# A change to a kernel

A Trainium2 kernel in Tile. Each change is traced through the code before it is run; then its result is given, and at the end why.

## The inputs

From the reference program:

~~~python
kernel_name = 'mk_adaln_ffn_d2_seqx_r8_12a081'
~~~

The reference program's inputs, by name, type and shape:

~~~text
x: float32 [8, 128, 512]
itok_B_2_6: int32 [8]
itok_B_0_23: int32 [8]
L0_cond_W_gate: float32 [1376, 512]
L0_cond_W_up: float32 [1376, 512]
L0_cond_W_down: float32 [512, 1376]
L0_cond_A_gate: float32 [1, 16, 16, 512]
L0_cond_B_gate: float32 [1, 16, 1376, 16]
L0_cond_A_up: float32 [1, 16, 16, 512]
L0_cond_B_up: float32 [1, 16, 1376, 16]
L0_cond_A_down: float32 [1, 16, 16, 1376]
L0_cond_B_down: float32 [1, 16, 512, 16]
L0_ffn_gate_w: float32 [1792, 512]
L0_ffn_gate_su: float32 [1792, 4]
L0_ffn_gate_sv: float32 [4, 512]
L0_ffn_up_w: float32 [1792, 512]
L0_ffn_up_su: float32 [1792, 4]
L0_ffn_up_sv: float32 [4, 512]
L0_ffn_down_w: float32 [512, 1792]
L0_ffn_down_su: float32 [512, 4]
L0_ffn_down_sv: float32 [4, 1792]
L1_cond_W: float32 [512, 512]
L1_cond_b: float32 [512]
L1_cond_lora_As: float32 [32, 512, 16]
L1_cond_lora_Bs: float32 [32, 16, 512]
L1_ffn_gate_q: int32 [1792, 512]
L1_ffn_gate_s: float32 [1792, 4]
L1_ffn_up_q: int32 [1792, 512]
L1_ffn_up_s: float32 [1792, 4]
L1_ffn_down_q: int32 [512, 1792]
L1_ffn_down_s: float32 [512, 14]
~~~

## The kernel

This version passes the check below. Parts that the changes do not touch are left out, as marked.

~~~python
from contextlib import ExitStack
import concourse.bass as bass
import concourse.tile as tile
from concourse import mybir
from concourse._compat import with_exitstack
F32 = mybir.dt.float32
F32R = mybir.dt.float32r
I32 = mybir.dt.int32
AF = mybir.ActivationFunctionType
ALU = mybir.AluOpType
P = 128
NB = 8
T = 1024
TB = 512
NTB = T // TB
G = 32
NG = P // G
TG = T // NG
H = 512
KC = H // P
R = 16
F0 = 1376
NF0 = 11
F0P = NF0 * P
FF = 1792
NF = FF // P
RS = 4
CA = 2 * KC + NF0
B_WIDTH = 2 * F0P + H
AHEAD = 3
QBUFS = 10
WARM = 2
NS = H + NF * P
LAG = 2
# ... lines 35 to 60 left out
):
    nc = tc.nc
    nc_mm = nc.tensor.matmul
    in_order = tc.keep_in_program_order
    def mm(*args, **kwargs):
        in_order(nc_mm(*args, **kwargs))
    def pool(stack, name: str, side: str, bufs: int = 1):
        return stack.enter_context(
            tc.tile_pool(name=name, side=side, bufs=bufs, reuse_waits="tile")
        )
    const = pool(ctx, "const", "left")
    left0, right0 = ExitStack(), ExitStack()
    wgu_pool = pool(left0, "wgu", "left", AHEAD + 2)
    wd_pool = pool(right0, "wd", "right", NF)
    f32_banks = ExitStack()
    psum = f32_banks.enter_context(
        tc.tile_pool(name="psum", bufs=8, space=bass.MemoryType.PSUM)
    )
    def bank(name: str):
        return psum.tile([P, TB], F32, tag="bank", name=name)
    scale_parts = const.tile([P, NS], F32R, tag="scale_parts", name="scale_parts")
# ... lines 82 to 84 left out
    for _ in range(WARM):
        mm(warm, zeros[:, :P], zeros, start=True, stop=True)
    def index_tile(which: str, engine, idx: bass.AP):
        a = const.tile([P, NB], I32, tag=f"a_{which}", name=f"a_{which}")
        in_order(engine.dma_start(out=a, in_=idx.to_broadcast([P, NB])))
        return a
    def row_index_tile(which: str, engine, idx_rows: bass.AP):
        b = const.tile([P, 1], I32, tag=f"b_{which}", name=f"b_{which}")
        in_order(engine.dma_start(out=b, in_=idx_rows))
        return b
    x = [const.tile([P, T], F32, tag=f"x{k}", name=f"x{k}") for k in range(KC)]
    def load_x(engine, k: int, tb: int):
        in_order(
            engine.dma_start(out=x[k][:, bass.ts(tb, TB)], in_=xT[:, k, bass.ts(tb, TB)])
        )
    load_x(nc.scalar, 0, 0)
    ia0 = index_tile("0", nc.scalar, idx0)
    partition = const.tile([P, NB], I32, tag="partition", name="partition")
    nc.gpsimd.iota(partition, pattern=[[0, NB]], base=0, channel_multiplier=1)
    batches = const.tile([P, NB], I32, tag="batches", name="batches")
    nc.gpsimd.iota(batches, pattern=[[1, NB]], base=0, channel_multiplier=0)
    def index(name: str, cols: int, dtype=I32):
        return const.tile([P, cols], dtype, tag=name, name=name)
    def bits(name: str, shift: int, mask: int, times: int, plus: int):
        to = index(name, 1)
        in_order(
            nc.vector.tensor_scalar(
                to, partition[:, 0:1], shift, mask, ALU.logical_shift_right, ALU.bitwise_and
            )
        )
        in_order(nc.vector.tensor_scalar(to, to, times, plus, ALU.mult, ALU.add))
        return to
    def rows_of(name: str, of, times: int, plus):
        to = index(name, of.shape[1])
        in_order(nc.vector.scalar_tensor_tensor(to, of, times, plus, op0=ALU.mult, op1=ALU.add))
        return to
# ... lines 121 to 131 left out
    is_batch = const.tile([P, 2, NB], F32, tag="is_batch", name="is_batch")
# ... lines 133 to 137 left out
    picked = const.tile([P, 2, NB], F32, tag="picked", name="picked")
# ... lines 139 to 153 left out
    row_batch = const.tile([P, 1], I32, tag="row_batch", name="row_batch")
    nc.vector.tensor_single_scalar(row_batch, partition[:, 0:1], R * (NB // NTB - 1), ALU.bitwise_and)
    def batch_mask(layer: int, scale: float):
        m = const.tile([P, NB // NTB], F32, tag=f"mask_{layer}", name=f"mask_{layer}")
        for i in range(NB // NTB):
            nc.vector.tensor_scalar(
                m[:, i : i + 1], row_batch, float(R * i), scale, ALU.is_equal, ALU.mult
            )
        return m
    mask0 = batch_mask(0, 0.5)
    mask1 = batch_mask(1, 2.0)
    pair_batch = const.tile([P, 1], I32, tag="pair_batch", name="pair_batch")
    nc.vector.tensor_single_scalar(pair_batch, partition[:, 0:1], G - R, ALU.bitwise_and)
    mask4 = const.tile([P, 2], F32, tag="mask4", name="mask4")
    for i in range(2):
        nc.vector.tensor_scalar(
            mask4[:, i : i + 1], pair_batch, float(R * i), 0.5, ALU.is_equal, ALU.mult
        )
    def gather_rows(to, table: bass.AP, rows):
        in_order(
            nc.gpsimd.indirect_dma_start(
                out=to, out_offset=None, in_=table,
                in_offset=bass.IndirectOffsetOnAxis(ap=rows, axis=0),
            )
        )
    class Adapters:
        def __init__(self, pool, raw_pool, name: str, table: bass.AP, rows, chunks: int):
            self.table, self.rows = table, rows
            self.raw = raw_pool.tile([P, NB, chunks * R], F32, tag=f"ga1_{name}", name=f"ga1_{name}")
            self.a = pool.tile([P, chunks, NB * R], F32, tag=f"ga_{name}", name=f"ga_{name}")
        def gather(self, batches):
            for b in batches:
                gather_rows(self.raw[:, b], self.table, self.rows[:, b : b + 1])
        def arrange(self, engine, batches: slice):
            to = self.a.rearrange("p c (b r) -> p b c r", r=R)
            of = self.raw.rearrange("p b (c r) -> p b c r", r=R)
            in_order(engine(to[:, batches], of[:, batches]))
    def gather_b(pool, name: str, table: bass.AP, rows, width: int):
        m = pool.tile([P, width], F32, tag=f"gb_{name}", name=f"gb_{name}")
        gather_rows(m, table, rows)
        return m
    def low_rank(pool, name: str, a, chunks, src, mask, ps=None):
        ps = bank(f"pt_{name}") if ps is None else ps
# ... lines 197 to 202 left out
        t = pool.tile([P, TB], F32, tag=f"t_{name}", name=f"t_{name}")
        for pair in range(2):
# ... lines 205 to 210 left out
        return t
    def expand(banks, b, columns, ts, fresh=(), more=(), go_on=()):
        for turn in range(len(banks)):
            for tb in range(NTB):
                i = (turn + tb) % len(banks)
                if banks[i][tb] is None:
                    continue
                rows = bass.ts(tb, P // NTB)
                mm(
                    banks[i][tb], b[rows, columns[i] : columns[i] + P], ts[i][rows, :],
                    start=(i, tb) in fresh, stop=(i, tb) not in more,
                    skip_group_check=(i, tb) in go_on,
                )
    def weight_forms(engine, a11, a12, a21, a22, s1, s2, s4, pinned=False):
        in_order(engine.tensor_tensor(s1, a21, a22, ALU.add))
        for to, x1, x2 in ((s2, s1, a11), (s4, a12, s2), (a21, a11, a21)):
            made = engine.tensor_tensor(to, x1, x2, ALU.subtract)
            if pinned:
                in_order(made)
    def token_forms(place, src, pinned: bool, then=None):
        first, second = (bass.ts(tb, TB) for tb in range(NTB))
        K2 = KC // 2
        b = {
            "11": [src[k][:, first] for k in range(K2)],
            "12": [src[k][:, second] for k in range(K2)],
            "21": [src[K2 + k][:, first] for k in range(K2)],
            "22": [src[K2 + k][:, second] for k in range(K2)],
        }
        for t, x1, x2 in (
            ("T3", "22", "12"), ("T1", "12", "11"), ("T2", "22", "T1"), ("T4", "21", "T2")
        ):
            b[t] = []
            for k in range(K2):
                to = place(t, k)
                made = nc.vector.tensor_tensor(to, b[x1][k], b[x2][k], ALU.subtract)
                if pinned:
                    in_order(made)
                b[t].append(to)
            if t == "T3" and then is not None:
                then(to)
        return b
    def own_tiles(pool, name: str):
        return lambda t, k: pool.tile([P, TB], F32, tag=f"{t}{k}", name=f"{t}_{name}{k}")
    def product(ps, a, b, start: bool, stop: bool, goes_on=False):
        for n, (w, src) in enumerate(zip(a, b)):
            mm(
                ps, w, src, start=start and n == 0, stop=stop and n == len(b) - 1,
                skip_group_check=goes_on,
            )
    ready = {}
    def load_c(f: int, after=None):
        wgu = wgu_pool.tile([P, 2, KC, P], F32, tag="wgu", name=f"wgu_c{f}")
        if after is not None:
            in_order(nc.vector.tensor_copy(wgu[:, 0, 0, 0:1], after[:, 0:1]))
        if f:
            in_order(nc.sync.dma_start(out=wgu, in_=c_gu[f]))
        wd = wd_pool.tile([P, H], F32, tag="wd", name=f"wd_c{f}")
        ready["c", f] = wgu, wd
    def load_c_down(f: int):
        in_order(nc.sync.dma_start(out=ready["c", f][1], in_=c_down[f]))
    def gate_up_forms(layer: str, f: int, engine):
        wgu, wd = ready[layer, f][:2]
        s = wgu_pool.tile([P, 3, KC // 2, P], F32, tag="s", name=f"s_{layer}{f}")
        k1, k2 = slice(0, KC // 2), slice(KC // 2, KC)
        g, u = wgu[:, 0], wgu[:, 1]
        weight_forms(engine, g[:, k1], g[:, k2], u[:, k1], u[:, k2], *(s[:, i] for i in range(3)))
        a = {
            1: g[:, k1], 2: g[:, k2], 7: u[:, k1], 4: u[:, k2],
            5: s[:, 0], 6: s[:, 1], 3: s[:, 2],
        }
        ready[layer, f] = {i: [w[:, k] for k in range(KC // 2)] for i, w in a.items()}, wd
    def finish_c(f: int):
        gate_up_forms("c", f, nc.vector if f < 3 else nc.gpsimd)
    which = const.tile([P, 2], I32, tag="which", name="which")
    keep = const.tile([P, 2, 2], F32, tag="keep", name="keep")
# ... lines 286 to 294 left out
    def scale_piece(pool, i: int):
        cols = slice(i * H, min((i + 1) * H, NS))
        n = cols.stop - cols.start
        raw = pool.tile([P, H], F32, tag="scale_raw", name=f"scale_raw_{i}")
# ... lines 299 to 312 left out
        def split():
            part, low = scale_parts[:, cols], raw[:, :n]
            in_order(nc.scalar.copy(part, low))
            in_order(nc.gpsimd.tensor_tensor(low, low, part.bitcast(F32), ALU.subtract))
            keep_hi, keep_lo = (keep[:, min(i, 1), j : j + 1] for j in range(2))
            in_order(nc.vector.tensor_scalar(part, part.bitcast(F32), keep_hi, None, ALU.mult))
            in_order(
                nc.vector.scalar_tensor_tensor(
                    part, low, keep_lo, part.bitcast(F32), op0=ALU.mult, op1=ALU.add
                )
            )
        return split
    def load_f(f: int):
        wgu = wgu_pool.tile([P, 2, KC, P], F32, tag="wgu", name=f"wgu_f{f}")
        in_order(nc.sync.dma_start(out=wgu, in_=f_gu[f]))
        wd = wd_pool.tile([P, H], F32, tag="wd", name=f"wd_f{f}")
        in_order(nc.sync.dma_start(out=wd, in_=f_down[f]))
        ready["f", f] = wgu, wd
    def finish_f(f: int):
        wgu, wd = ready["f", f]
        pw = [bank(f"pw_{f}_{s}") for s in range(3)]
        for k in range(KC):
            for s in range(3):
                rows, ks = slice(s * G, s * G + 4 * RS), bass.ts(k, P)
                sv, su = scale_parts[rows, ks], scale_parts[rows, H + f * P : H + (f + 1) * P]
                mm(pw[s][:, ks], *((su, sv) if s == 2 else (sv, su)), start=True, stop=True)
        for s in range(2):
            nc.vector.tensor_tensor(
                wgu[:, s].rearrange("p k f -> p (k f)"),
                wgu[:, s].rearrange("p k f -> p (k f)"), pw[s], ALU.mult,
            )
        nc.vector.tensor_tensor(wd, wd, pw[2], ALU.mult)
        gate_up_forms("f", f, nc.gpsimd)
    units = [("c", f) for f in range(NF0)] + [("f", f) for f in range(NF)]
    load = {"c": load_c, "f": load_f}
    finish = {"c": finish_c, "f": finish_f}
    def prepare(layer: str, f: int):
        n = units.index((layer, f))
        for ahead, do in ((AHEAD, load), (AHEAD - 1, finish)):
            if n + ahead < len(units):
                which, at = units[n + ahead]
                do[which](at)
    acts = {}
    def gate_up(
        act_pool, temps, layer: str, f: int, b, adapters=None, first=False, last=False, between=()
    ):
        a = ready[layer, f][0]
        mul = (nc.vector if last else nc.gpsimd).tensor_tensor
        def temp(what: str):
            return temps.tile([P, TB], F32, tag=what, name=f"{what}_{layer}{f}", bufs=2)
        def new(i: int):
            return bank(f"p{i}_{layer}{f}")
        act = [act_pool.tile([P, TB], F32, tag="act", name=f"act_{layer}{f}_{tb}") for tb in range(2)]
        add = nc.vector.tensor_tensor
        done = adapters is None
        p1, u, v = temp("p1"), temp("u"), temp("v")
        ps = {}
        def of(i: int, src: str, stop: bool = True):
            ps[i] = new(i)
            product(ps[i], a[i], b[src], True, stop)
            return ps[i]
        def onto(i: int, src: str, bank_of: int):
            product(ps[bank_of], a[i], b[src], False, done, True)
        nc.scalar.copy(p1, of(1, "11"))
# ... lines 377 to 393 left out
        for do in between[:1]:
            do()
        of(4, "T4", done)
        for do in between[1:]:
# ... lines 398 to 404 left out
        x4 = ps[4]
        def finish():
            if adapters is not None:
                x8 = new(8)
                adapters([[x2, x3], [x4, x8]], {(1, 1)}, () if first else {(0, 0), (0, 1)})
            if first:
                add(p1, x2, p1, ALU.add)
            nc.scalar.activation(p1, p1 if first else x2, AF.Silu)
            add(act[0], x4, v, ALU.add)
            mul(act[0], act[0], p1, ALU.mult)
            add(u, x3, u, ALU.add)
            nc.scalar.activation(u, u, AF.Silu)
            if adapters is not None:
                add(act[1], x8, act[1], ALU.add)
            mul(act[1], act[1], u, ALU.mult)
        for tb in range(NTB):
            acts[f, tb] = act[tb]
        return finish
    def down(pool, layer: str, n: int, to, plus: bool, hooks, adapters=None):
        pairs = n // 2
        K2 = KC // 2
        blocks = {"11": 0, "12": 1, "21": 2, "22": 3}
# ... lines 427 to 430 left out
        for j in range(pairs):
            wd = [ready[layer, 2 * j + i][1] for i in range(2)]
            s = pool.tile([P, 3, H // 2], F32, tag=f"ds{j}", name=f"ds_{layer}{j}")
            halves = [w[:, bass.ts(i, H // 2)] for i in range(2) for w in wd]
            weight_forms(nc.vector, *halves, *(s[:, i] for i in range(3)), True)
            for i, w in zip((1, 2, 7, 4, 5, 6, 3), (*halves, *(s[:, i] for i in range(3)))):
                a[i].append([w[:, bass.ts(m, P)] for m in range(K2)])
        def form(t: str, x1: str, x2: str, place):
            b[t] = []
            for j in range(pairs):
                out_ = place(j)
                in_order(nc.vector.tensor_tensor(out_, b[x1][j], b[x2][j], ALU.subtract))
                b[t].append(out_)
        def at(o: int, tb: int):
            return to[o][:, bass.ts(tb, TB)]
        banks = {}
        def sums(i: int, m: int, src: str, into=None, start=True, single=None, stop=True, goes_on=False):
            ps = banks[i, m] = bank(f"d{i}_{layer}{m}") if into is None else into
            alone = single is not None and n % 2
            product(ps, [w[m] for w in a[i]], b[src], start, stop and not alone, goes_on)
            if alone:
                leftover(ps, m, *single, False, stop, goes_on)
            return ps
        def leftover(ps, m: int, row: int, tb: int, start: bool, stop: bool, goes_on=False):
            wd = ready[layer, n - 1][1]
            mm(
                ps, wd[:, bass.ts(m + 2 * row, P)], acts[n - 1, tb], start=start, stop=stop,
                skip_group_check=goes_on,
            )
        def hook(i: int):
            if i in hooks:
                hooks[i]()
        def plus_bank(o: int, tb: int, ps):
            nc.vector.tensor_tensor(at(o, tb), ps, at(o, tb), ALU.add)
        def temp(what: str, m: int):
            return pool.tile([P, TB], F32, tag=f"{what}{m}", name=f"{what}_{layer}{m}")
# ... lines 467 to 469 left out
        form("T3", "22", "12", lambda j: pool.tile([P, TB], F32, tag=f"dt{j}", name=f"dt_{layer}{j}"))
        def moved(o: int, tb: int, ps):
            if plus:
                plus_bank(o, tb, ps)
            else:
                nc.scalar.copy(at(o, tb), ps)
# ... lines 476 to 516 left out
    with ExitStack() as c_layer:
        act_c = pool(c_layer, "act_c", "right", 2 * NF0)
        l0 = pool(c_layer, "l0", "right")
        xf, top = ExitStack(), ExitStack()
        x_forms = pool(xf, "x_forms", "left")
        temps = pool(top, "temps_c", "right")
        load_c(0)
        w0 = ready["c", 0][0]
        def load_w0(s: int, ks: slice):
            in_order(nc.sync.dma_start(out=w0[:, s, ks], in_=c_gu[0, :, s, ks]))
        load_w0(0, slice(0, KC // 2))
        load_x(nc.sync, 1, 0)
        load_x(nc.scalar, 2, 0)
        load_w0(0, slice(KC // 2, KC))
# ... lines 531 to 536 left out
        finish_c(0)
        def load_next(last):
            load_c(1, last)
            load_c(2)
        b_x = token_forms(own_tiles(x_forms, "x"), x, True, load_next)
# ... lines 542 to 545 left out
        b_rows4 = temps.tile([P, 2, F0P], F32, tag="b_rows4", name="b_rows4")
# ... lines 547 to 554 left out
        b0_down = l0.tile([P, H], F32, tag="b0_down", name="b0_down")
# ... lines 556 to 571 left out
        def rows4(tb: int, s: int):
            return bass.ts(NTB * tb + s, G)
        def gate_up_low_rank():
            ps = bank("pt_gu")
            for q2 in range(2):
                for k in range(KC):
                    for tb in range(NTB):
                        for s in range(2):
                            q = 2 * tb + q2
                            mm(
                                ps[rows4(tb, s), bass.ts(q2, TG)],
                                up_adapters.a[:, s * KC + k, bass.ts(q, G)], x[k][:, bass.ts(q, TG)],
                                start=(k == 0), stop=(k == KC - 1),
                            )
            t = temps.tile([P, TB], F32, tag="t_gu", name="t_gu")
            nc.vector.tensor_tensor(
                t.rearrange("p (q b s) -> p q b s", q=2, b=2),
                ps.rearrange("p (q b s) -> p q b s", q=2, b=2),
                mask4.unsqueeze(1).unsqueeze(3).to_broadcast([P, 2, 2, TG // 2]), ALU.mult,
            )
            t0.append(t)
        def gate_up_adapters(f: int):
            def add(banks, fresh, go_on):
                for q2 in range(2):
                    for tb in range(NTB):
                        for s in range(2):
                            rows = rows4(tb, s)
                            mm(
                                banks[s][tb][:, bass.ts(q2, TG)],
                                b_rows4[rows, q2, bass.ts(f, P)], t0[0][rows, bass.ts(q2, TG)],
                                start=(s, tb) in fresh, stop=(s, tb) in fresh or q2 == 1,
                                skip_group_check=(s, tb) in go_on,
                            )
            return add
        first_unit = None
        def first_low_rank():
            for half in range(2):
                up_adapters.arrange(nc.scalar.copy, slice(half * NB // 2, (half + 1) * NB // 2))
            gate_up_low_rank()
        for f in range(NF0):
            prepare("c", f)
# ... lines 613 to 625 left out
            if f == 8:
                down_adapters_a.arrange(nc.scalar.copy, slice(0, NB))
            finishing = gate_up(
                act_c, temps, "c", f, b_x, gate_up_adapters(f), f == 0, f == NF0 - 1,
                (first_low_rank, first_unit) if f == 1 else (),
            )
            if f:
# ... lines 633 to 638 left out
        h = [h_pool.tile([P, T], F32, tag=f"h{k}", name=f"h{k}") for k in range(KC)]
        td = []
        def down_low_rank():
            td.append(
                low_rank(
                    l0, "d", down_adapters_a.a, range(NF0),
                    lambda f, q: acts[f, q // 2][:, bass.ts(q % 2, TG)], mask0,
                )
            )
        def down_adapters(m: int, banks, **kinds):
            expand(banks, b0_down, [m * P, (m + 2) * P], [td[0], td[0]], **kinds)
        with ExitStack() as top:
            down(pool(top, "down_c", "right"), "c", NF0, h, False, {1: down_low_rank}, down_adapters)
    f_layer = ExitStack()
    act_f = pool(f_layer, "act_f", "right", 2 * NF)
    with ExitStack() as top:
        temps = pool(top, "temps_f", "right")
        b_h = token_forms(own_tiles(temps, "h"), h, False)
        for f in range(NF):
            prepare("f", f)
            gate_up(act_f, temps, "f", f, b_h, last=f == NF - 1)()
    left0.close()
    early = pool(ctx, "early", "left")
    one = early.tile([P, P], F32, tag="one", name="one")
    in_order(nc.gpsimd.memset(one, 1.0))
# ... lines 664 to 670 left out
    g_rows = early.tile([NF * 2 * KC, P], F32, tag="g_rows", name="g_rows")
    nc.sync.dma_start(out=g_rows, in_=s_gu.rearrange("f (c p) -> (f c) p", p=P))
    d_rows = early.tile([NF, KC, P], F32, tag="d_rows", name="d_rows")
    nc.sync.dma_start(out=d_rows, in_=s_down.rearrange("f (k p) -> f k p", p=P))
    sg = early.tile([P, NF, 2, KC], F32, tag="sg", name="sg")
    sd = early.tile([P, KC, NF], F32, tag="sd", name="sd")
    def turn_scales():
        ps = bank("scales")
        n = NF * 2 * KC
        mm(ps[:, :n], g_rows, one[:n, :n], start=True, stop=True)
        nc.vector.tensor_copy(sg.rearrange("p f s k -> p (f s k)"), ps[:, :n])
        ps = bank("scales_down")
        for o in range(KC):
            mm(ps[:, bass.ts(o, NF)], d_rows[:, o, :], one[:NF, :NF], start=True, stop=True)
        nc.vector.tensor_copy(sd.rearrange("p o f -> p (o f)"), ps[:, : KC * NF])
    lw = early.tile([P, KC, H], F32, tag="lw", name="lw")
    nc.sync.dma_start(out=lw, in_=l_w)
    lb = early.tile([P, KC], F32, tag="lb", name="lb")
    nc.sync.dma_start(out=lb, in_=l_b)
    b1 = gather_b(early, "1", l_bm, b1_rows, H)
# ... lines 691 to 693 left out
    l_forms = early.tile([P, 3, KC // 2, H // 2], F32, tag="l_forms", name="l_forms")
# ... lines 695 to 702 left out
    l1 = ctx.enter_context(tc.tile_pool(name="l1", side="right", bufs=1, reuse_waits="tile"))
    def load_q(f: int):
        wgu = l1.tile([P, 2, KC, P], F32R, tag="wgu_q", name=f"wgu_q{f}", bufs=QBUFS)
        nc.gpsimd.dma_start(out=wgu, in_=q_gu[f])
        wd = l1.tile([P, H], F32R, tag="wd_q", name=f"wd_q{f}", bufs=QBUFS)
        nc.gpsimd.dma_start(out=wd, in_=q_down[f])
        ready["q", f] = wgu, wd
# ... lines 710 to 712 left out
    parts = [
        [l1.tile([P, T], F32R, tag=f"{which}{k}", name=f"h_{which}{k}") for k in range(KC)]
        for which in ("hi", "lo")
# ... lines 716 to 719 left out
    def spare(tag: str, what: str):
        both = l1.tile([P, 2, TB], F32, tag=tag, name=what, bufs=2)
        return [both[:, i] for i in range(2)]
    l_tiles = {
        what: spare(tag, f"l_{what}")
        for what, tag in (
            ("T3", "sum00"), ("T1", "sum00"), ("T2", "sum02"), ("T4", "sum02"),
            ("c22", "sum10"), ("p1", "sum10"), ("u", "sil_q"), ("v", "sil_q"),
        )
    }
    b_x = token_forms(lambda t, k: l_tiles[t][k], x, True)
    banks = {}
    def l_sum(i: int, m: int, src: str, onto=None, stop=True):
        ps = banks[i, m] = bank(f"l{i}_{m}") if onto is None else banks[onto, m]
        product(
            ps, [l_of[i][:, k, bass.ts(m, P)] for k in range(KC // 2)], b_x[src],
            onto is None, stop, onto is not None,
        )
        return ps
    def l_finish(o: int, tb: int, of):
        hi, lo = (part[o][:, halves[tb]] for part in parts)
        plus = lb[:, o : o + 1]
        in_order(nc.scalar.activation(hi, of, AF.Identity, bias=plus))
        in_order(
            nc.vector.scalar_tensor_tensor(
                lo, of, plus, hi.bitcast(F32), op0=ALU.add, op1=ALU.subtract
            )
        )
    def l_added(to, ps, plus):
        in_order(nc.vector.tensor_tensor(to, ps, plus, ALU.add))
    p1, u, v, c22 = (l_tiles[what] for what in ("p1", "u", "v", "c22"))
    two = range(2)
# ... lines 752 to 788 left out
    pairs = in_pairs.enter_context(
        tc.tile_pool(name="pairs", bufs=4, space=bass.MemoryType.PSUM, reuse_waits="tile")
    )
    def pair(name: str):
        return pairs.tile([P, NTB, TB], F32, tag="pair", name=name)
    sums = {}
    def summed(ps, w, src, at):
        for n, part in enumerate(src):
            in_order(
                nc.tensor.matmul(ps, w, part[:, at], start=(n == 0), stop=(n == len(src) - 1))
            )
    def scaled(to, ps, scale, plus=None):
        if plus is None:
            in_order(nc.scalar.activation(to, ps, AF.Identity, scale=scale))
        else:
            in_order(
                nc.vector.scalar_tensor_tensor(
                    to, ps, scale, plus, op0=ALU.mult, op1=ALU.add
                )
            )
    def added(to, a, b, op):
        in_order(nc.gpsimd.tensor_tensor(to, a, b, op))
    def unit_tile(what: str, f: int, bufs: int, dtype=F32):
        return l1.tile([P, T], dtype, tag=what, name=f"{what}_{f}", bufs=bufs)
# ... lines 813 to 816 left out
        to = sums[f, s, k - k % 2 if s == 0 else 0][:, at]
        w, src = ready["q", f][0][:, s, k, :], [part[k] for part in parts]
# ... lines 819 to 827 left out
    def gate_added(f: int, at=whole):
        added(sums[f, 0, 0][:, at], sums[f, 0, 0][:, at], sums[f, 0, 2][:, at], ALU.add)
    def down_group(f: int, o: int, on_act=False, at=whole, into=None):
        w, src, scale = ready["q", f][1][:, bass.ts(o, P)], acts["q", f], sd[:, o, f : f + 1]
        if into is None:
# ... lines 833 to 839 left out
        to = x[o][:, at]
# ... lines 841 to 847 left out
    def y_added(f: int, o: int, at=whole):
        added(x[o][:, at], x[o][:, at], ys[f, o][:, at], ALU.add)
    def silu(f: int, at=whole):
        if ("sil", f) not in sums:
            sums["sil", f] = unit_tile("sil_q", f, 2)
        in_order(nc.scalar.activation(sums["sil", f][:, at], sums[f, 0, 0][:, at], AF.Silu))
    def gated_q(f: int, at=whole):
        if ("q", f) not in acts:
            acts["q", f] = [unit_tile(f"act_{w}", f, 3, F32R) for w in ("hi", "lo")]
        up = sums[f, 1, 0][:, at]
        added(up, up, sums["sil", f][:, at], ALU.mult)
    def first_bits(f: int, at=whole):
        in_order(nc.scalar.copy(acts["q", f][0][:, at], sums[f, 1, 0][:, at]))
    def rest(f: int, at=whole):
        hi, lo = acts["q", f]
        added(lo[:, at], sums[f, 1, 0][:, at], hi[:, at].bitcast(F32), ALU.subtract)
# ... lines 864 to 894 left out
    last = ctx.enter_context(
        tc.tile_pool(name="last", bufs=8, space=bass.MemoryType.PSUM, reuse_waits="tile")
    )
    def single(name: str):
        return last.tile([P, TB], F32, tag="bank", name=name)
    def down_half(f: int, o: int, tb: int, on_act: bool):
        down_group(f, o, on_act, halves[tb], single(f"d_q{f}_{o}_{tb}"))
    def down_halves(f: int, o: int, on_act: bool):
        for tb in range(NTB):
            down_half(f, o, tb, on_act)
    def y_halves_added(f: int, o: int):
        for at in halves:
            y_added(f, o, at)
    f = NF - 1
    def half_unit(s: int, k: int, tb: int):
        gate_or_up(f, s, k, halves[tb], single(f"gu{s}_q{f}_{tb}_{k}"))
    at = halves[0]
# ... lines 912 to 929 left out
    d, at = f - 1, halves[1]
# ... lines 931 to 949 left out
    down_halves(d, 2, False)
    def store(engine, o: int, tb: int):
        in_order(engine.dma_start(out=out[:, o, halves[tb]], in_=x[o][:, halves[tb]]))
    for o in (1, 0, 2, 3):
# ... lines 954 to 963 left out
def _layouts(inputs):
    import numpy as np
    a = {k: np.asarray(v) for k, v in inputs.items()}
    def padded(w, axis):
        grow = [(0, 0)] * w.ndim
        grow[axis] = (0, F0P - F0)
        return np.pad(w, grow)
    def gate_up(g, u):
        w = np.stack([g, u]).reshape(2, -1, P, KC, P)
        return w.transpose(1, 4, 0, 3, 2)
    def chunked_a(w):
        s, r, n = w.shape
        return w.reshape(s, r, n // P, P).transpose(0, 3, 2, 1)
# ... lines 977 to 1029 left out
def kernel(**inputs):
# ... lines 1031 to 1035 left out
    for name, v in _layouts(inputs).items():
        arrays[f"in_{name}_dram"] = v
        args.append(
            nc.dram_tensor(
# ... lines 1040 to 1042 left out
    args.append(nc.dram_tensor("out_0_dram", (P, KC, T), F32, kind="ExternalOutput").ap())
# ... lines 1044 to 1049 left out
~~~

## The check

Each version is built for the chip and then run in the instruction-level simulator with its race detector on. The run must end, and the outputs must be finite and agree with the reference within bounds. A version can fail by a data race, a semaphore race, a deadlock, NaN or inf, wrong values, a read of memory that it has not written, or a refusal by the build. The simulator fills memory that was never written with NaN and refuses most reads of bytes that still belong to an earlier tile. Tile gives a tile its slot at its first write; tiles of one tag take their slots in the order in which the code first writes them, while other ready work may be reordered; a deadlock over slots is found when the kernel is built.

## Change 1, to the kernel above

~~~diff
--- before.py
+++ after.py
@@ -70,7 +70,7 @@
         )
     const = pool(ctx, "const", "left")
     left0, right0 = ExitStack(), ExitStack()
-    wgu_pool = pool(left0, "wgu", "left", AHEAD + 2)
+    wgu_pool = pool(left0, "wgu", "left")
     wd_pool = pool(right0, "wd", "right", NF)
     f32_banks = ExitStack()
     psum = f32_banks.enter_context(
@@ -227,7 +227,7 @@
             made = engine.tensor_tensor(to, x1, x2, ALU.subtract)
             if pinned:
                 in_order(made)
-    def token_forms(place, src, pinned: bool, then=None):
+    def token_forms(place, src, pinned: bool, then=None, order=("T3", "T1", "T2", "T4")):
         first, second = (bass.ts(tb, TB) for tb in range(NTB))
         K2 = KC // 2
         b = {
@@ -236,9 +236,9 @@
             "21": [src[K2 + k][:, first] for k in range(K2)],
             "22": [src[K2 + k][:, second] for k in range(K2)],
         }
-        for t, x1, x2 in (
-            ("T3", "22", "12"), ("T1", "12", "11"), ("T2", "22", "T1"), ("T4", "21", "T2")
-        ):
+        operands = {"T3": ("22", "12"), "T1": ("12", "11"), "T2": ("22", "T1"), "T4": ("21", "T2")}
+        for t in order:
+            x1, x2 = operands[t]
             b[t] = []
             for k in range(K2):
                 to = place(t, k)
@@ -258,29 +258,47 @@
                 skip_group_check=goes_on,
             )
     ready = {}
+    def weights(layer: str, f: int):
+        if f % 2 == 0:
+            ready[layer, "raw", f // 2] = wgu_pool.tile(
+                [P, 2, 2 * KC, P], F32, tag="raw", name=f"raw_{layer}{f // 2}", bufs=3
+            )
+        return ready[layer, "raw", f // 2][:, f % 2]
+    def down_weights(layer: str, f: int):
+        ready[layer, "down", f] = wd_pool.tile([P, H], F32, tag="wd", name=f"wd_{layer}{f}")
+        return ready[layer, "down", f]
     def load_c(f: int, after=None):
-        wgu = wgu_pool.tile([P, 2, KC, P], F32, tag="wgu", name=f"wgu_c{f}")
+        w = weights("c", f)
         if after is not None:
-            in_order(nc.vector.tensor_copy(wgu[:, 0, 0, 0:1], after[:, 0:1]))
+            in_order(nc.vector.tensor_copy(w[:, 0, 0:1], after[:, 0:1]))
         if f:
-            in_order(nc.sync.dma_start(out=wgu, in_=c_gu[f]))
-        wd = wd_pool.tile([P, H], F32, tag="wd", name=f"wd_c{f}")
-        ready["c", f] = wgu, wd
+            in_order(nc.sync.dma_start(out=w, in_=c_gu[f].rearrange("p s k f -> p (s k) f")))
+        down_weights("c", f)
     def load_c_down(f: int):
-        in_order(nc.sync.dma_start(out=ready["c", f][1], in_=c_down[f]))
-    def gate_up_forms(layer: str, f: int, engine):
-        wgu, wd = ready[layer, f][:2]
-        s = wgu_pool.tile([P, 3, KC // 2, P], F32, tag="s", name=f"s_{layer}{f}")
-        k1, k2 = slice(0, KC // 2), slice(KC // 2, KC)
-        g, u = wgu[:, 0], wgu[:, 1]
-        weight_forms(engine, g[:, k1], g[:, k2], u[:, k1], u[:, k2], *(s[:, i] for i in range(3)))
-        a = {
-            1: g[:, k1], 2: g[:, k2], 7: u[:, k1], 4: u[:, k2],
-            5: s[:, 0], 6: s[:, 1], 3: s[:, 2],
-        }
-        ready[layer, f] = {i: [w[:, k] for k in range(KC // 2)] for i, w in a.items()}, wd
+        in_order(nc.sync.dma_start(out=ready["c", "down", f], in_=c_down[f]))
+    def block(w, i: int):
+        return w[:, 2 * i : 2 * i + 2] if len(w.shape) == 3 else w[:, :, 2 * i : 2 * i + 2]
+    def gate_up_forms(layer: str, units, engine, pinned=False):
+        n = units[0] // 2
+        if units[0] % 2 == 0:
+            ready[layer, "s", n] = wgu_pool.tile(
+                [P, 2, 6, P], F32, tag="s", name=f"s_{layer}{n}", bufs=2
+            )
+        raw, s = ready[layer, "raw", n], ready[layer, "s", n]
+        of = slice(0, 2) if len(units) == 2 else units[0] % 2
+        weight_forms(
+            engine, *(block(raw[:, of], i) for i in range(4)), *(block(s[:, of], i) for i in range(3)),
+            pinned,
+        )
+        for f in units:
+            w, t = raw[:, f % 2], s[:, f % 2]
+            a = {
+                1: block(w, 0), 2: block(w, 1), 7: block(w, 2), 4: block(w, 3),
+                5: block(t, 0), 6: block(t, 1), 3: block(t, 2),
+            }
+            ready[layer, f] = {i: [x[:, k] for k in range(KC // 2)] for i, x in a.items()}
     def finish_c(f: int):
-        gate_up_forms("c", f, nc.vector if f < 3 else nc.gpsimd)
+        gate_up_forms("c", (f,), nc.vector if f < 3 else nc.gpsimd)
     which = const.tile([P, 2], I32, tag="which", name="which")
     keep = const.tile([P, 2, 2], F32, tag="keep", name="keep")
     for i, bit in enumerate((2 * RS, RS)):
@@ -322,44 +340,58 @@
                 )
             )
         return split
-    def load_f(f: int):
-        wgu = wgu_pool.tile([P, 2, KC, P], F32, tag="wgu", name=f"wgu_f{f}")
-        in_order(nc.sync.dma_start(out=wgu, in_=f_gu[f]))
-        wd = wd_pool.tile([P, H], F32, tag="wd", name=f"wd_f{f}")
-        in_order(nc.sync.dma_start(out=wd, in_=f_down[f]))
-        ready["f", f] = wgu, wd
-    def finish_f(f: int):
-        wgu, wd = ready["f", f]
-        pw = [bank(f"pw_{f}_{s}") for s in range(3)]
-        for k in range(KC):
-            for s in range(3):
-                rows, ks = slice(s * G, s * G + 4 * RS), bass.ts(k, P)
-                sv, su = scale_parts[rows, ks], scale_parts[rows, H + f * P : H + (f + 1) * P]
-                mm(pw[s][:, ks], *((su, sv) if s == 2 else (sv, su)), start=True, stop=True)
-        for s in range(2):
-            nc.vector.tensor_tensor(
-                wgu[:, s].rearrange("p k f -> p (k f)"),
-                wgu[:, s].rearrange("p k f -> p (k f)"), pw[s], ALU.mult,
-            )
-        nc.vector.tensor_tensor(wd, wd, pw[2], ALU.mult)
-        gate_up_forms("f", f, nc.gpsimd)
-    units = [("c", f) for f in range(NF0)] + [("f", f) for f in range(NF)]
-    load = {"c": load_c, "f": load_f}
-    finish = {"c": finish_c, "f": finish_f}
-    def prepare(layer: str, f: int):
-        n = units.index((layer, f))
-        for ahead, do in ((AHEAD, load), (AHEAD - 1, finish)):
-            if n + ahead < len(units):
-                which, at = units[n + ahead]
-                do[which](at)
+    def load_f(n: int):
+        for f in (2 * n, 2 * n + 1):
+            w = weights("f", f)
+            in_order(nc.sync.dma_start(out=w, in_=f_gu[f].rearrange("p s k f -> p (s k) f")))
+    def load_f_down(n: int):
+        for f in (2 * n, 2 * n + 1):
+            in_order(nc.sync.dma_start(out=down_weights("f", f), in_=f_down[f]))
+    def scale_f(n: int, half: int):
+        raw, wd = ready["f", "raw", n], ready["f", "down", 2 * n + half]
+        pw = [bank(f"pw_{n}_{half}_{s}") for s in range(3)]
+        rows = [slice(s * G, s * G + 4 * RS) for s in range(3)]
+        of_units = [H + f * P for f in (2 * n, 2 * n + half, 2 * n + 2)]
+        for k in range(2):
+            for s in range(2):
+                mm(
+                    pw[s][:, bass.ts(k, 2 * P)], scale_parts[rows[s], bass.ts(2 * half + k, P)],
+                    scale_parts[rows[s], of_units[0] : of_units[2]], start=True, stop=True,
+                )
+            if k == 0:
+                mm(
+                    pw[2], scale_parts[rows[2], of_units[1] : of_units[1] + P],
+                    scale_parts[rows[2], :H], start=True, stop=True,
+                )
+        def scale():
+            for s in range(2):
+                w = block(raw, 2 * s + half)
+                in_order(
+                    nc.vector.tensor_tensor(
+                        w, w, pw[s].rearrange("p (k u f) -> p u k f", k=2, u=2), ALU.mult
+                    )
+                )
+            in_order(nc.vector.tensor_tensor(wd, wd, pw[2], ALU.mult))
+        return scale
+    def prepare_c(f: int):
+        if f + AHEAD < NF0:
+            load_c(f + AHEAD)
+        if f + AHEAD - 1 < NF0:
+            finish_c(f + AHEAD - 1)
+        if f == NF0 - 3:
+            load_f(0)
+            load_f_down(0)
+        if f >= NF0 - 2:
+            scale_f(0, f - NF0 + 2)()
+        if f == NF0 - 1:
+            load_f(1)
+            gate_up_forms("f", (0, 1), nc.gpsimd)
     acts = {}
     def gate_up(
-        act_pool, temps, layer: str, f: int, b, adapters=None, first=False, last=False, between=()
+        act_pool, temp, layer: str, f: int, b, adapters=None, first=False, last=False, between=()
     ):
-        a = ready[layer, f][0]
+        a = ready[layer, f]
         mul = (nc.vector if last else nc.gpsimd).tensor_tensor
-        def temp(what: str):
-            return temps.tile([P, TB], F32, tag=what, name=f"{what}_{layer}{f}", bufs=2)
         def new(i: int):
             return bank(f"p{i}_{layer}{f}")
         act = [act_pool.tile([P, TB], F32, tag="act", name=f"act_{layer}{f}_{tb}") for tb in range(2)]
@@ -429,7 +461,7 @@
         }
         a = {i: [] for i in range(1, 8)}
         for j in range(pairs):
-            wd = [ready[layer, 2 * j + i][1] for i in range(2)]
+            wd = [ready[layer, "down", 2 * j + i] for i in range(2)]
             s = pool.tile([P, 3, H // 2], F32, tag=f"ds{j}", name=f"ds_{layer}{j}")
             halves = [w[:, bass.ts(i, H // 2)] for i in range(2) for w in wd]
             weight_forms(nc.vector, *halves, *(s[:, i] for i in range(3)), True)
@@ -452,7 +484,7 @@
                 leftover(ps, m, *single, False, stop, goes_on)
             return ps
         def leftover(ps, m: int, row: int, tb: int, start: bool, stop: bool, goes_on=False):
-            wd = ready[layer, n - 1][1]
+            wd = ready[layer, "down", n - 1]
             mm(
                 ps, wd[:, bass.ts(m + 2 * row, P)], acts[n - 1, tb], start=start, stop=stop,
                 skip_group_check=goes_on,
@@ -521,9 +553,10 @@
         x_forms = pool(xf, "x_forms", "left")
         temps = pool(top, "temps_c", "right")
         load_c(0)
-        w0 = ready["c", 0][0]
+        w0 = ready["c", "raw", 0][:, 0]
         def load_w0(s: int, ks: slice):
-            in_order(nc.sync.dma_start(out=w0[:, s, ks], in_=c_gu[0, :, s, ks]))
+            to = w0[:, s * KC + ks.start : s * KC + ks.stop]
+            in_order(nc.sync.dma_start(out=to, in_=c_gu[0, :, s, ks]))
         load_w0(0, slice(0, KC // 2))
         load_x(nc.sync, 1, 0)
         load_x(nc.scalar, 2, 0)
@@ -603,13 +636,15 @@
                                 skip_group_check=(s, tb) in go_on,
                             )
             return add
+        def unit_temp(f: int):
+            return lambda what: temps.tile([P, TB], F32, tag=what, name=f"{what}_c{f}", bufs=2)
         first_unit = None
         def first_low_rank():
             for half in range(2):
                 up_adapters.arrange(nc.scalar.copy, slice(half * NB // 2, (half + 1) * NB // 2))
             gate_up_low_rank()
         for f in range(NF0):
-            prepare("c", f)
+            prepare_c(f)
             if 2 <= f <= 6:
                 split_piece()
             if 1 <= f <= 5:
@@ -626,7 +661,7 @@
             if f == 8:
                 down_adapters_a.arrange(nc.scalar.copy, slice(0, NB))
             finishing = gate_up(
-                act_c, temps, "c", f, b_x, gate_up_adapters(f), f == 0, f == NF0 - 1,
+                act_c, unit_temp(f), "c", f, b_x, gate_up_adapters(f), f == 0, f == NF0 - 1,
                 (first_low_rank, first_unit) if f == 1 else (),
             )
             if f:
@@ -653,10 +688,218 @@
     act_f = pool(f_layer, "act_f", "right", 2 * NF)
     with ExitStack() as top:
         temps = pool(top, "temps_f", "right")
-        b_h = token_forms(own_tiles(temps, "h"), h, False)
-        for f in range(NF):
-            prepare("f", f)
-            gate_up(act_f, temps, "f", f, b_h, last=f == NF - 1)()
+        own = own_tiles(temps, "h")
+        b_h = token_forms(
+            lambda t, k: h[k][:, bass.ts(1, TB)] if t == "T3" else own(t, k), h, True,
+            order=("T1", "T3", "T2", "T4"),
+        )
+        tokens2 = {}
+        def second_tokens(i: int, src: str):
+            b1, b2 = b_h[src]
+            to = x[len(tokens2)].rearrange("p (i t) -> p i t", t=TB // 2)
+            left, right = (bass.ts(q, TB // 2) for q in range(2))
+            t = {w: to[:, n] for n, w in enumerate(("1", "2", "3", "4"))}
+            for w, x1, x2 in (
+                ("1", b1[:, right], b1[:, left]), ("3", b2[:, right], b1[:, right]),
+                ("2", b2[:, right], t["1"]), ("4", b2[:, left], t["2"]),
+            ):
+                in_order(nc.vector.tensor_tensor(t[w], x1, x2, ALU.subtract))
+            tokens2[i] = {
+                1: b1[:, left], 2: b2[:, left], 3: b2[:, right], 4: t["4"],
+                5: t["1"], 6: t["2"], 7: t["3"],
+            }
+        def scaling(n: int):
+            todo = {}
+            def first():
+                todo[0] = scale_f(n, 0)
+            def then():
+                todo[0]()
+                todo[1] = scale_f(n, 1)
+            def last():
+                todo[1]()
+                forms_of(n)
+            return first, then, last
+        def forms_of(n: int):
+            gate_up_forms("f", (2 * n, 2 * n + 1), nc.gpsimd, True)
+            raw, s = ready["f", "raw", n], ready["f", "s", n]
+            to = wgu_pool.tile([P, 4, 3, P], F32, tag="s2", name=f"s2_{n}")
+            a = ready["f", "second", n] = {}
+            def chunks(unit: int, c: int, of):
+                return of[:, unit].rearrange("p (i c) f -> p c i f", c=2)[:, c]
+            for i0, products, of in (
+                (0, (2, 7), lambda u, c: chunks(u, c, raw[:, :, 2:6])),
+                (2, (4,), lambda u, c: chunks(u, c, raw[:, :, 6:8])),
+                (3, (3,), lambda u, c: chunks(u, c, s[:, :, 4:6])),
+            ):
+                forms = to[:, i0 : i0 + len(products)].rearrange("p i w f -> p w i f")
+                blocks = [of(u, c) for u in range(2) for c in range(2)]
+                weight_forms(nc.gpsimd, *blocks, *(forms[:, w] for w in range(3)), True)
+                for j, i in enumerate(products):
+                    w11, w12, w21, w22 = (w[:, j] for w in blocks)
+                    s1, s2, s4 = (forms[:, w, j] for w in range(3))
+                    a[i] = {1: w11, 2: w12, 7: w21, 4: w22, 5: s1, 6: s2, 3: s4}
+        def two_units(n: int, tail):
+            fs = (2 * n, 2 * n + 1)
+            a, a2 = [ready["f", f] for f in fs], ready["f", "second", n]
+            act = [
+                [act_f.tile([P, TB], F32, tag="act", name=f"act_f{f}_{tb}") for tb in range(NTB)]
+                for f in fs
+            ]
+            for f, both in zip(fs, act):
+                for tb in range(NTB):
+                    acts[f, tb] = both[tb]
+            two = range(2)
+            def temp(what: str, tag: str, bufs: int = 1):
+                return temps.tile([P, 2, TB], F32, tag=tag, name=f"{what}_f{n}", bufs=bufs)
+            def banks(i):
+                return [bank(f"p{i}_f{n}_{u}") for u in two]
+            def full(ps, u: int, i: int, src: str):
+                product(ps, a[u][i], b_h[src], True, True)
+            def small(ps, at: int, i: int, j: int, start: bool):
+                mm(
+                    ps[:, bass.ts(at, TB // 2)], a2[i][j], tokens2[i][j], start=start, stop=True,
+                    skip_group_check=not start,
+                )
+            def add(to, x1, x2):
+                in_order(nc.vector.tensor_tensor(to, x1, x2, ALU.add))
+            def pair(z: str, r, order, between, at):
+                z1, z5 = (bank(f"z{z}{i}_f{n}") for i in (1, 5))
+                def both(ps, j: int, start: bool):
+                    for m, i in enumerate(order):
+                        small(ps, m, i, j, start and m == 0)
+                def copied(blocks: slice):
+                    src = z1.rearrange("p (m t) -> p m t", m=2)
+                    size = blocks.stop - blocks.start
+                    if size > 1:
+                        src = src.unsqueeze(2).to_broadcast([P, 2, size, TB // 2])
+                        in_order(nc.scalar.copy(r[:, :, blocks], src))
+                    else:
+                        in_order(nc.scalar.copy(r[:, :, blocks.start], src))
+                both(z1, 1, True)
+                copied(slice(0, 1))
+                both(z5, 5, True)
+                at(0)
+                both(z1, 6, False)
+                copied(slice(1, 2))
+                at(1)
+                both(z1, 7, False)
+                copied(slice(2, 4))
+                at(2)
+                def fifth():
+                    to = r.rearrange("p m (i j) t -> p m i j t", j=2)[:, :, :, 1]
+                    src = z5.rearrange("p (m t) -> p m t", m=2)
+                    add(to, src.unsqueeze(2).to_broadcast([P, 2, 2, TB // 2]), to)
+                return fifth
+            def r_tile(what: str, bufs: int = 1):
+                return temps.tile([P, 2, 4, TB // 2], F32, tag=what, name=f"{what}_f{n}", bufs=bufs)
+            def of_product(r, m: int):
+                return r[:, m].rearrange("p b t -> p (b t)")
+            first, then, last = scaling(n + 1) if n + 1 < NF // 2 else (lambda: None,) * 3
+            p1 = temp("p1", "p1v")
+            b1 = banks(1)
+            for u in two:
+                full(b1[u], u, 1, "11")
+                in_order(nc.scalar.copy(p1[:, u], b1[u]))
+            tail()
+            first()
+            r27 = r_tile("r27")
+            u_ = temp("u", "uu")
+            b6 = []
+            def sixth(u: int):
+                b6.append(bank(f"p6_f{n}_{u}"))
+                full(b6[u], u, 6, "T2")
+                add(u_[:, u], b6[u], p1[:, u])
+            def amid27(k: int):
+                if k == 0:
+                    small(b1[0], 0, 2, 2, False)
+                else:
+                    sixth(k - 1)
+            fifth27 = pair("a", r27, (2, 7), None, amid27)
+            small(b1[0], 1, 2, 3, False)
+            small(b1[1], 0, 2, 4, False)
+            small(b6[0], 0, 7, 2, False)
+            small(b6[0], 1, 7, 3, False)
+            small(b6[1], 0, 7, 4, False)
+            fifth27()
+            c11 = [of_product(r27, 0)[:, bass.ts(u, TB)] for u in two]
+            for u in two:
+                add(c11[u], b1[u], c11[u])
+                in_order(nc.scalar.activation(c11[u], c11[u], AF.Silu))
+            v = [of_product(r27, 1)[:, bass.ts(u, TB)] for u in two]
+            for u in two:
+                add(v[u], b6[u], v[u])
+            add(of_product(r27, 1), of_product(r27, 1), p1.rearrange("p u t -> p (u t)"))
+            then()
+            b5 = banks(5)
+            for u in two:
+                full(b5[u], u, 5, "T1")
+                add(act[u][1], b5[u], v[u])
+            last()
+            r43 = r_tile("r43")
+            b4 = banks(4)
+            def amid43(k: int):
+                if k == 0:
+                    small(b4[0], 0, 4, 2, True)
+                    small(b4[0], 1, 4, 3, False)
+                elif k == 1:
+                    small(b4[1], 0, 4, 4, True)
+                    small(b5[0], 0, 3, 2, False)
+                    small(b5[0], 1, 3, 3, False)
+                else:
+                    small(b5[1], 0, 3, 4, False)
+            fifth43 = pair("b", r43, (4, 3), None, amid43)
+            half = bass.ts(0, TB // 2)
+            other = bass.ts(1, TB // 2)
+            add(act[0][0], b4[0], v[0])
+            add(act[1][0][:, half], b4[1][:, half], v[1][:, half])
+            for u in two:
+                add(u_[:, u], b5[u], u_[:, u])
+            def finish(mul):
+                fifth43()
+                r4, r3 = (of_product(r43, m) for m in two)
+                add(act[0][0], act[0][0], r4[:, :TB])
+                add(act[1][0][:, half], act[1][0][:, half], r4[:, bass.ds(TB, TB // 2)])
+                add(act[1][0][:, other], v[1][:, other], r4[:, bass.ds(TB + TB // 2, TB // 2)])
+                for u in two:
+                    in_order(mul(act[u][0], act[u][0], c11[u], ALU.mult))
+                add(r3, r3, u_.rearrange("p u t -> p (u t)"))
+                for u in two:
+                    c12 = r3[:, bass.ts(u, TB)]
+                    in_order(nc.scalar.activation(c12, c12, AF.Silu))
+                    in_order(mul(act[u][1], act[u][1], c12, ALU.mult))
+            return finish
+        load_f_down(1)
+        load_f(2)
+        load_f_down(2)
+        first, then, last = scaling(1)
+        early_temps = {
+            what: temps.tile(shape, F32, tag=tag, name=f"{what}_f0")
+            for what, tag, shape in (
+                ("p1", "p1v", [P, 2, TB]), ("u", "uu", [P, 2, TB]), ("v", "r27", [P, 2, 2 * TB]),
+            )
+        }
+        def unit_temp(f: int):
+            return lambda what: early_temps[what][:, f, :TB]
+        gate_up(act_f, unit_temp(0), "f", 0, b_h, between=(first, then))()
+        last()
+        second_tokens(2, "21")
+        second_tokens(7, "T3")
+        gate_up(act_f, unit_temp(1), "f", 1, b_h)()
+        second_tokens(4, "T4")
+        second_tokens(3, "22")
+        rest_of = None
+        def nothing():
+            pass
+        for n in range(1, NF // 2):
+            if n + 2 < NF // 2:
+                load_f(n + 2)
+                load_f_down(n + 2)
+            tail = (lambda r: lambda: r(nc.gpsimd.tensor_tensor))(rest_of) if rest_of else nothing
+            rest_of = two_units(n, tail)
+        rest_of(nc.vector.tensor_tensor)
+        for k in range(KC):
+            for tb in range(NTB):
+                load_x(nc.sync, k, tb)
     left0.close()
     early = pool(ctx, "early", "left")
     one = early.tile([P, P], F32, tag="one", name="one")
~~~

### Trace

1. Hunks in order.
- `wgu_pool` loses `AHEAD + 2` and takes one buffer by default.
- `token_forms` gains `order`.
- `weights` makes tag "raw" (two units per tile, `bufs=3`); "s" becomes a pair tile (`bufs=2`); "wd" tiles move to `ready[layer, "down", f]`.
- `gate_up_forms` takes one or two units.
- `load_f`, `load_f_down` and `scale_f` work on pairs; `prepare_c` replaces `prepare`.
- `gate_up` receives `temp`; `down` and `leftover` read the new key; `load_w0` uses flat chunks.
- The F layer gets in-place T3, second-level forms (tag "s2", tokens in `x`), `two_units`, and reloads of `x`.

2. "raw", three slots of 2*8*128*4 = 8192 B. The order is c0..c5, f0..f6. In `prepare_c(1)`, `load_c(4)` makes c2, the third slot. In `prepare_c(3)`, `load_c(6)` makes c3 in c0's slot (units 0, 1), whose products are already issued. At f=8 `load_f(0)` takes c3 (units 6, 7); at f=10 `load_f(1)` takes c4 (8, 9); `load_f(2)` takes c5 after unit 10. In the loop at n, raw n+2 takes raw n-1, whose products end inside `two_units(n-1)`; the deferred `finish` reads no weights. All earlier work, so no slot cycle.

3. "s", two slots. `finish_c(2)` makes s1. `finish_c(4)` at f=2 makes s2 in s0's slot, units 0 and 1, already issued. At f=10 `gate_up_forms("f", (0, 1), ...)` takes c4's slot (units 8, 9). `forms_of(n+1)` takes that of n-1. The unused half of c5 in raw and s is never selected: with one unit, `of = units[0] % 2`.

4. "s2" has one slot. Is it asked for too early? `last()` runs `forms_of(n + 1)`, creating s2_(n+1), before `pair("b", r43, (4, 3), ...)` reads `a2[4]` and `a2[3]`, partly in s2_n. The first write on GpSimd must therefore wait for TensorE matmuls written later. Do those matmuls need that write? They need s2_n, tokens, raw, s, and banks emptied by ScalarE and VectorE. ScalarE's first write of r43 waits for the previous `finish`, whose GpSimd multiplies stand in `tail()`, before this `forms_of`. VectorE's work here reads banks, r27 and u_. Nothing in that chain comes after the blocked GpSimd instruction, so it is a stall. This holds if `in_order` keeps order per engine; were it one order across engines, it would be a slot cycle. The helper's body is not printed, so this remains the main risk.

5. PSUM, eight banks. In `two_units`: b1 takes 2, `tail()` empties the old z5, `first()` holds 3 pw, z1 and z5 make 7, b6[0] makes 8. b6[1] would be the ninth, but `copied(slice(2, 4))`, z1's last read, precedes `at(2)`; z1 is freed by ScalarE without needing b6[1]. Later c11, v and fifth27 free b1, b6 and z5, and `todo[0]()` frees pw. Then 3 pw and 2 b5 are live; `todo[1]()` frees pw, needing no later matmul, before z1, z5 and two b4 are needed. At the end only z5 is carried into the next b1. No bank cycle appears in the printed lines; the middle of `gate_up` is omitted, so its bank count with `first` cannot be formed.

6. Accumulation bits. `small(ps, m, i, j, start and m == 0)` starts one half of z1 or z5 and gives the other half no start. The Trainium skill, PSUM page, states that the first matmul clears bits over the whole bank in its quadrants and an unset bit overwrites. All 128 output partitions are written, so the second half overwrites rather than adding to old data. Afterwards j=6 and j=7 add. b4[1] has its right half unwritten; reads use `b4[1][:, half]` only. b1, b5 and b6 start as full 512 columns, then take half-width additions.

7. Reads between accumulations: z1 is read by ScalarE at P1, P1+P6, P1+P6+P7. Tile tracks those same-bank accesses, with TensorE and ScalarE serialized. Likewise b5 is read for `act[u][1]`, then accumulated on. No unordered collision is visible.

8. Algebra of the second level. Blocks (unit, chunk) are w11, w12, w21, w22; `weight_forms` overwrites w21 by w11-w21, used as product 7. Tokens are T1, T3, T2, T4 in dependency order. r blocks: 0 = P1, 1 = P1+P6+P5, 2 = P1+P6+P7, 3 = P1+P6+P7+P5. Direct sums put j=2 at unit 0 left, j=3 at unit 0 right, j=4 at unit 1 left. These give the four output blocks. At the outer level c11 = M1+M2; v = M6+M7+M1; act1 = v+M5; act0 = v+M4; and r3+u_ = M3+M1+M6+M5. The roles match `gate_up`'s.

9. Does the in-place w21 damage first-level weights? Second-level forms touch raw chunks 2..7 and s chunks 4..5. `full` uses products 1, 6 and 5: raw 0..1, s 2..3 and s 0..1. Disjoint. Units 0 and 1 never call `forms_of(0)`.

10. T3 is written over h's "12". `order=("T1", "T3", "T2", "T4")` reads "12" for T1 first; T3 is its last use. The visible products use 11, 21, 22, T1..T4. `x` is overwritten by four token sets, i = 2, 7, 4, 3 into x0..x3, each 4*256 columns, all written before `two_units(1)`. Afterwards `load_x` restores all eight halves, ordered after token reads by tile dependencies, before the L layer reads `x`.

11. Scaling. pw[s] columns (k, u, f) pair with raw chunk 2*(2*s+half)+k = 4*s+2*half+k; the lhsT is column block `2 * half + k`. Correct for both halves. pw[2] takes unit 2n+half against all H, shape [128, 512], matching wd. Each VectorE operation has one PSUM operand. GpSimd forms use SBUF only.

12. Temporaries. p1's next write precedes `tail()`, but old p1 has no reader in `finish`. u_, c11 and r43 are read by `finish`, and their successors are written after `tail()`. The early "v" is 2*1024*4 = 8192 B, equal to r27. "wd" has 14 slots: 11 c tiles plus f0, f1 leave one; the others follow C's down stage.

13. Space. F layer: wd 28672, act_f 57344, temps 12288+24576 = 36864, wgu 24576+12288+6144 = 43008, scale_parts 9216, x 16384, h 16384; sum 207872. The Trainium skill, SBUF page, leaves about 212992 B. The omitted constants and small tiles must fit in about 5,000 B. The total cannot be closed exactly, nor that of the C layer, which grew by 7168 B.

14. Forecast: a pass is likelier. Ranked risks: the single s2 slot (deadlock), space, then values. The riskiest access is s2_(n+1)'s first write, closed as far as printed by `tail()` preceding `last()` and by pair b needing only s2_n.

Verdict before the run: it passes the check (chance of passing: 69 in 100).

### Result

The version passed the check.

## Why change 1 passed

A near version deadlocked:

~~~text
DeadlockException: Deadlock detected!
Tile wd_c10_770 (needed by I-960, InstDMACopy from kernel.py::278) is waiting for a slot of tag 'wd' of pool 'wd' (bufs=14); all of that tag's slots are held by wd_c0_150, wd_c1_172, wd_c2_175, wd_c3_233, wd_c4_272, wd_c5_390, wd_c6_480, wd_c7_555, wd_c8_632, wd_c9_707, wd_f0_827, wd_f1_830, wd_f2_947, wd_f3_950.
If the tiles on a line above must be live at the same time, raise bufs= for their tag or give some of them another tag.
  line 1281, in kernel: with tile.TileContext(nc) as tc:
~~~

From that version to this one:

~~~diff
--- before.py
+++ after.py
@@ -345,4 +345,6 @@
             w = weights("f", f)
             in_order(nc.sync.dma_start(out=w, in_=f_gu[f].rearrange("p s k f -> p (s k) f")))
+    def load_f_down(n: int):
+        for f in (2 * n, 2 * n + 1):
             in_order(nc.sync.dma_start(out=down_weights("f", f), in_=f_down[f]))
     def scale_f(n: int, half: int):
@@ -379,4 +381,5 @@
         if f == NF0 - 3:
             load_f(0)
+            load_f_down(0)
         if f >= NF0 - 2:
             scale_f(0, f - NF0 + 2)()
@@ -866,5 +869,7 @@
                     in_order(mul(act[u][1], act[u][1], c12, ALU.mult))
             return finish
+        load_f_down(1)
         load_f(2)
+        load_f_down(2)
         first, then, last = scaling(1)
         early_temps = {
@@ -889,4 +894,5 @@
             if n + 2 < NF // 2:
                 load_f(n + 2)
+                load_f_down(n + 2)
             tail = (lambda r: lambda: r(nc.gpsimd.tensor_tensor))(rest_of) if rest_of else nothing
             rest_of = two_units(n, tail)
~~~

The place that decides is tag "wd", whose pool is made with `NF` buffers, 14 slots. The C layer's `down` needs all eleven `wd_c` tiles together: pairs c0 to c9 through `ready[layer, "down", 2 * j + i]`, c10 through `leftover`.

In this version `prepare_c` takes `load_f_down(0)` at f = 8, adding f0 and f1: 13 tiles. At f = 10 `load_f(1)` writes only the "raw" tile. `load_f_down(1)` stands after the C layer's `down`, where c slots come free.

In the near version `load_f` also issued the down-weight DMAs, so `load_f(1)` claimed f2 and f3. The message lists the holders: c0 to c9 and f0 to f3, 10 + 4 = 14, with `wd_c10_770` waiting at I-960. Eleven plus four is 15. The c slots come free only through `down`, which also needs `wd_c10`; the last reads of the f tiles, in the F layer's `down`, come later still. The message names the holders but not that return edge, which is likely from the code. The call that loads c10 is left out; the message shows its first write came after f3's.

The deciding rule is the one that the check states, a tile gets its slot at its first write, together with Tile's release of a slot only after the tile's last access. That deadlock gave no program. The passing run settles nothing about the chip.

The trace in hindsight. Step 12 decided it: "11 c tiles plus f0, f1 leave one; the others follow C's down stage". That is 13 of 14, and the near version's 15 is the fault it excludes. It did not follow when c10 is first written, but 13 fit in any order.

Step 2 is inexact at n = 1: raw f0's products, for units 0 and 1, end in the two `gate_up` calls before the loop, since `two_units(0)` never runs; they are still earlier work, so its conclusion stands. Step 13 recounts to 207872 B, leaving about 5,000 B of about 208 KiB, and the C-layer growth to 7168 B.

The pass settles for this build step 4's doubt about the single "s2" slot and `in_order`, step 5's unseen banks in `gate_up`, and step 13's unseen constants. Those rested on left-out lines or an unprinted helper. Step 14 ranked "s2" as the riskiest; the near run shows that "wd" was also close to deadlock: it has one slot spare here, and two more tiles claimed early overfilled it.

To carry over. When prefetch for the next layer shares a tag with tiles the current layer must hold together, count the tiles first written before that layer's last stage against `bufs`, and check separately each kind of tile that one load helper claims.
